# A change to a kernel

A Trainium2 kernel in Tile for eight cores. Each change is traced through the code before it is run; then its result is given, and at the end why.

## The inputs

From the reference program:

~~~python
kernel_name = 'mk_recurrent_d1_jaxref_r8_866521'
~~~

The reference program's inputs, by name, type and shape, before any split over the cores:

~~~text
L0_attn_x: bfloat16 [4, 1024, 128]
L0_attn_w_qkv: bfloat16 [384, 128]
L0_attn_b_qkv: bfloat16 [384]
L0_attn_w_lepe: bfloat16 [128, 1, 3]
L0_attn_b_lepe: bfloat16 [128]
L0_ffn_g_shared: bfloat16 [128]
L0_ffn_W1_s: bfloat16 [2, 128, 512]
L0_ffn_b1_s: bfloat16 [2, 512]
L0_ffn_W2_s: bfloat16 [2, 512, 128]
L0_ffn_b2_s: bfloat16 [2, 128]
L0_ffn_g_routed: bfloat16 [128]
L0_ffn_W1_r: bfloat16 [8, 128, 512]
L0_ffn_b1_r: bfloat16 [8, 512]
L0_ffn_W2_r: bfloat16 [8, 512, 128]
L0_ffn_b2_r: bfloat16 [8, 128]
L0_ffn_centroids: bfloat16 [128, 8]
~~~

## The kernel

This version passes the check below. Parts that the changes do not touch are left out, as marked.

~~~python
import numpy as np
import ml_dtypes
from contextlib import ExitStack
from concourse import bass, mybir
AF = mybir.ActivationFunctionType
ALU = mybir.AluOpType
AX = mybir.AxisListType
F32 = mybir.dt.float32
BF16 = mybir.dt.bfloat16
I32 = mybir.dt.int32
C = 128
NK = 8
NQ = 4
NH = 16
NG = 4
NR = 8
CAP = 64
SHIFT = 80.0
CAP_MAX = CAP + 0.5
RS_MAX = 2e31
AVW = 5
def input_shard_spec():
    return {"L0_attn_x": (("core_a", "core_b"), None, None)}
def _tables():
# ... lines 25 to 48 left out
    con = np.concatenate([np.eye(128), np.triu(np.ones((128, 128)), 1), np.tile(np.arange(1, CAP + 1), (128, 1))], axis=1)
    return out, ind, con.astype(ml_dtypes.bfloat16)
def kernel(tc, ins, outs):
# ... lines 52 to 58 left out
    def after(a, b):
        tc.add_manual_dep(a.ins, b.ins.name, mybir.DependencyInfo(mybir.DependencyClass.NoSync, mybir.DependencyReason.DATA), reason="order")
    def order(*insts):
        for a, b in zip(insts[1:], insts):
            after(a, b)
    pid = nc.sync.partition_id()
    half = pid % 2
    oth = 1 - half
    es = ExitStack()
    with es:
        P = es.enter_context(tc.sbuf_pool(name="const", bufs=1))
        W2 = es.enter_context(tc.sbuf_pool(name="work", bufs=2))
        PP = es.enter_context(tc.sbuf_pool(name="pp", bufs=6))
        PA = es.enter_context(tc.psum_pool(name="pa", bufs=1))
        es_ps = es.enter_context(ExitStack())
        PS = es_ps.enter_context(tc.psum_pool(name="ps", bufs=3))
        def sbank(shape, dt, name):
            return PS.tile(shape, dt, name=name, tag="s")
        def abank(shape, dt, name):
            return PA.tile(shape, dt, name=name, tag="a")
        def mbank(shape, dt, name):
            return PA.tile(shape, dt, name=name, tag="m")
        x_sb = P.tile([128, NK, C], BF16, name="x_sb")
        xf = x[0, :, :]
        nc.sync.dma_start(out=x_sb[:, 0:4, :], in_=xf[bass.ds(half * 512, 512), :].rearrange("(p t) c -> p t c", t=4))
        nc.sync.dma_start(out=x_sb[:, 4:8, :], in_=xf[bass.ds(oth * 512, 512), :].rearrange("(p t) c -> p t c", t=4))
        con = P.tile([128, 256 + CAP], BF16, name="con")
        nc.scalar.dma_start(out=con[:], in_=con_d[:, :])
        ident, tri, iota = con[:, 0:128], con[:, 128:256], con[:, 256:256 + CAP]
        wq_sb = P.tile([128, 3, C], BF16, name="wq_sb")
        nc.scalar.dma_start(out=wq_sb[:], in_=ins["L0_attn_w_qkv"][:, :].rearrange("(s p) c -> p s c", p=128))
        brow = P.tile([128, 256], BF16, name="brow")
        nc.vector.memset(brow[:], 0.0)
        nc.scalar.dma_start(out=brow[0:1, :], in_=ins["L0_attn_b_qkv"][0:256].unsqueeze(0))
        cent = P.tile([128, 8], BF16, name="cent")
        nc.scalar.dma_start(out=cent[:], in_=ins["L0_ffn_centroids"][:, :])
        vrow = P.tile([2, C], BF16, name="vrow")
        b1 = P.tile([64, 512], BF16, name="b1")
        nc.scalar.dma_start(out=b1[8:10, :], in_=ins["L0_ffn_b1_s"][:, :])
        nc.scalar.dma_start(out=vrow[0:1, :], in_=ins["L0_ffn_g_shared"][:].unsqueeze(0))
        nc.sync.dma_start(out=vrow[1:2, :], in_=ins["L0_ffn_g_routed"][:].unsqueeze(0))
        nc.sync.dma_start(out=b1[40:42, :], in_=ins["L0_ffn_b1_s"][:, :])
        w1 = P.tile([128, 10, 512], BF16, name="w1")
        w2 = P.tile([128, 10, 4, C], BF16, name="w2")
        nc.sync.dma_start(out=w1[:, 0:2, :], in_=ins["L0_ffn_W1_s"][:, :, :].rearrange("e c h -> c e h"))
        for j in range(2):
            nc.sync.dma_start(out=b1[32 * j:32 * j + 8, :], in_=ins["L0_ffn_b1_r"][:, :])
        tab = P.tile([128, 194], F32, name="tab")
        nc.sync.dma_start(out=tab[:], in_=tab_d[bass.ds(half, 1), :, :].rearrange("o p f -> (o p) f"))
        nc.sync.dma_start(out=w1[:, 2:6, :], in_=ins["L0_ffn_W1_r"][0:4, :, :].rearrange("e c h -> c e h"))
        nc.sync.dma_start(out=w1[:, 6:10, :], in_=ins["L0_ffn_W1_r"][4:8, :, :].rearrange("e c h -> c e h"))
        lrow = P.tile([128, 5], BF16, name="lrow")
        nc.sync.dma_start(out=lrow[:, 0:3], in_=ins["L0_attn_w_lepe"][:, 0, :])
        nc.sync.dma_start(out=lrow[:, 3:4], in_=ins["L0_attn_b_lepe"][:].unsqueeze(1))
        nc.sync.dma_start(out=lrow[:, 4:5], in_=ins["L0_attn_b_qkv"][256:384].unsqueeze(1))
        nc.sync.dma_start(out=w2[:, 0:2, :, :], in_=ins["L0_ffn_W2_s"][:, :, :].rearrange("e (k h) c -> h e k c", h=128))
        nc.sync.dma_start(out=w2[:, 2:10, :, :], in_=ins["L0_ffn_W2_r"][:, :, :].rearrange("e (k h) c -> h e k c", h=128))
        b2 = P.tile([128, C], BF16, name="b2")
        nc.gpsimd.memset(b2[:], 0.0)
        nc.sync.dma_start(out=b2[0:8, :], in_=ins["L0_ffn_b2_r"][:, :])
        nc.sync.dma_start(out=b2[8:10, :], in_=ins["L0_ffn_b2_s"][:, :])
        indt = P.tile([128, 512], BF16, name="indt")
        nc.gpsimd.memset(indt[:], 0.0)
        nc.sync.dma_start(out=indt[0:3, :], in_=ind_d[bass.ds(half, 1), :, :].rearrange("o p f -> (o p) f"))
        nc.scalar.preload_act_table_set("natural_log_exp_and_others")
        ones0 = P.tile([128, 128], BF16, name="ones0")
        nc.vector.memset(ones0[:], 0.0)
        nc.vector.memset(ones0[0:1, :], 1.0)
        ones = P.tile([128, 128], BF16, name="ones")
        nc.vector.memset(ones[:], 1.0)
        kaug = [P.tile([128, NK, 4, 32], BF16, name=f"kaug{g}") for g in range(NG)]
        qauga = P.tile([128, NG, NQ, 4, 32], BF16, name="qauga")
        qaug = [qauga[:, g, :, :, :] for g in range(NG)]
        kTa = P.tile([128, NG, NK, C], BF16, name="kTa")
        kT = [kTa[:, g, :, :] for g in range(NG)]
        qTa = P.tile([128, NG, 512], BF16, name="qTa")
        qT = [qTa[:, g, :] for g in range(NG)]
        sel = P.tile([128, NQ, NR, 128], BF16, name="sel")
        vaug = P.tile([128, NK, NH + AVW - 1, 9], BF16, name="vaug")
        gate = P.tile([128, NQ, 16], BF16, name="gate")
        gT = P.tile([128, NQ, C], BF16, name="gT")
        def zero(eng, ap):
            eng.memset(ap.bitcast(F32), 0.0)
        zero(nc.vector, sel[:].rearrange("p t e s -> p (t e s)"))
        for g in range(NG):
            nc.gpsimd.memset(qaug[g][:, :, :, 24:32], 0.0)
            nc.gpsimd.memset(kaug[g][:, :, :, 24:32], 1.0)
        nc.gpsimd.memset(gate[:], 1.0)
        nc.gpsimd.memset(vaug[:, :, 0:NH, 8:9], 1.0)
        nc.gpsimd.memset(vaug[:, :, NH:, :], 0.0)
        nc.gpsimd.memset(gT[:], 0.0)
        es_pe = ExitStack()
        es_pe.enter_context(tc.manual_schedule(engines={mybir.EngineType.PE}))
        q_bank = sbank([128, 2, NQ, C], F32, "q_ps")
        q_ps = q_bank[:, 0, :, :]
        def warm(n):
            for _ in range(n):
                i = nc.tensor.matmul(q_bank[:, 1, :, :], lhsT=ones[:], rhs=ones[:].unsqueeze(1).to_broadcast([128, 4, 128]), start=True, stop=True, skip_group_check=True)
            return i
        warm(6)
        xT_ps = abank([128, NQ, C], BF16, "xT_ps")
        for t in range(NQ):
            nc.tensor.transpose(xT_ps[:, t, :], x_sb[:, t, :], ident)
        xT = P.tile([128, NQ, C], BF16, name="xT")
        nc.scalar.copy(xT[:], xT_ps[:])
        wt_ps = mbank([128, 3, C], BF16, "wt_ps")
        for s in range(3):
            nc.tensor.transpose(wt_ps[:, s, :], wq_sb[:, s, :], ident)
        wT = P.tile([128, 384], BF16, name="wT")
        nc.scalar.copy(wT[:], wt_ps[:].rearrange("p s c -> p (s c)"))
        k_ps = sbank([128, NK, C], F32, "k_ps")
        for b in range(2):
            nc.tensor.matmul(k_ps[:, 4 * b:4 * b + 4, :], lhsT=ones0[:], rhs=brow[:, 128:256].unsqueeze(1).to_broadcast([128, 4, 128]), start=True, stop=False, skip_group_check=True)
        nc.tensor.matmul(q_ps, lhsT=ones0[:], rhs=brow[:, 0:128].unsqueeze(1).to_broadcast([128, 4, 128]), start=True, stop=False, skip_group_check=True)
        eps2 = float(np.finfo(np.float32).eps)
        st = P.tile([128, NK, 6], F32, name="st")
        sa = P.tile([128, 12], F32, name="sa")
        sd = P.tile([128, NK], F32, name="sd")
        sv = P.tile([128, NK], F32, name="sv")
        lnv = P.tile([128, 12], F32, name="lnv")
        r = P.tile([128, 12], F32, name="r")
        nb = P.tile([128, 12], F32, name="nb")
        xn = P.tile([128, NK, C], BF16, name="xn")
        xr = P.tile([128, NQ, C], BF16, name="xr")
        xnT = P.tile([128, NK, C], BF16, name="xnT")
        xrS = P.tile([128, NQ, C], BF16, name="xrS")
# ... lines 185 to 194 left out
        nc.scalar.activation(lnv[:], lnv[:], AF.Ln)
        nc.scalar.activation(r[:], lnv[:], AF.Exp, scale=-0.5)
        nb_i = nc.vector.scalar_tensor_tensor(out=nb[:], in0=sa[:], scalar=-0.5, in1=r[:], op0=ALU.mult, op1=ALU.mult)
        for t in range(NK):
            if t == 4:
                nc.gpsimd.tensor_scalar(out=xn[:, t, :], in0=x_sb[:, t, :], scalar1=r[:, t:t + 1], scalar2=nb[:, t:t + 1], op0=ALU.mult, op1=ALU.add)
            elif t < 4:
                xn_i = nc.vector.tensor_scalar(out=xn[:, t, :], in0=x_sb[:, t, :], scalar1=r[:, t:t + 1], scalar2=nb[:, t:t + 1], op0=ALU.mult, op1=ALU.add)
            else:
                nc.scalar.activation(xn[:, t, :], x_sb[:, t, :], AF.Identity, bias=nb[:, t:t + 1], scale=r[:, t:t + 1])
        for t in range(NQ):
            xr_last = nc.gpsimd.tensor_scalar(out=xr[:, t, :], in0=x_sb[:, t, :], scalar1=r[:, 8 + t:9 + t], scalar2=nb[:, 8 + t:9 + t], op0=ALU.mult, op1=ALU.add)
        warm(4)
        vt_ps = mbank([128, 2], BF16, "vt_ps")
        nc.tensor.transpose(vt_ps[:], vrow[:], ident[0:2, 0:2])
        fcols = P.tile([128, 2], F32, name="fcols")
        fc_i = nc.vector.tensor_copy(fcols[:], vt_ps[:])
        lg = mbank([128, 5, 8], F32, "lg")
        for t in range(NQ):
            nc.tensor.matmul(lg[:, t, :], lhsT=xT[:, t, :], rhs=cent[:], start=True, stop=True)
        nc.tensor.matmul(lg[:, 4, :], lhsT=ones[:], rhs=cent[:], start=True, stop=True)
        xt_ps = [sbank([128, 4, C], BF16, "xt_ps"), abank([128, 4, C], BF16, "xt_ps1")]
        for t in range(NK):
            nc.tensor.transpose(xt_ps[t // 4][:, t % 4, :], xn[:, t, :], ident)
        warm(2)
        xnT_i = nc.vector.tensor_copy(xnT[:, 0:4, :], xt_ps[0][:])
        xnT_a = nc.scalar.copy(xnT[:, 4:8, :], xt_ps[1][:])
        k_mm = []
        for t in range(4):
            nc.tensor.matmul(q_ps[:, t, :], lhsT=xnT[:, t, :], rhs=wT[:, 0:128], start=False, stop=True, skip_group_check=True)
        for t in range(NK):
            k_mm.append(nc.tensor.matmul(k_ps[:, t, :], lhsT=xnT[:, t, :], rhs=wT[:, 128:256], start=False, stop=True, skip_group_check=True))
        phk = P.tile([128, NK, NH, 8], F32, name="phk")
        phq = P.tile([128, NQ, NH, 8], F32, name="phq")
        ek = P.tile([128, NK, C], F32, name="ek")
        eq = P.tile([128, NQ, C], F32, name="eq")
        exps = []
        exps.append(nc.scalar.activation(eq[:], q_ps, AF.Exp))
        exps.append(nc.scalar.activation(ek[:], k_ps[:], AF.Exp))
        lcs = P.tile([128, 8], F32, name="lcs")
        sg = P.tile([128, NQ, 8], F32, name="sg")
        m8 = P.tile([128, NQ, 8], F32, name="m8")
        ss = P.tile([128, NQ], F32, name="ss")
        lt = P.tile([128, NQ, 8], F32, name="lt")
        mask = P.tile([128, NQ, 8], BF16, name="mask")
        posm = P.tile([128, NQ, 8], BF16, name="posm")
        d = [nb_i, fc_i, xn_i]
        d.append(nc.vector.tensor_copy(lcs[:], lg[:, 4, :]))
        d.append(nc.vector.tensor_tensor(out=lt[:], in0=lcs[:].unsqueeze(1).to_broadcast([128, NQ, 8]), in1=nb[:, 0:4].unsqueeze(2).to_broadcast([128, NQ, 8]), op=ALU.mult))
        d.append(nc.vector.tensor_tensor(out=sg[:], in0=lg[:, 0:4, :], in1=r[:, 0:4].unsqueeze(2).to_broadcast([128, NQ, 8]), op=ALU.mult))
        d.append(xnT_i)
        d.append(nc.vector.tensor_tensor(out=sg[:], in0=sg[:], in1=lt[:], op=ALU.add))
        sg_i = nc.scalar.activation(sg[:], sg[:], AF.Exp, scale=-1.0)
        order(xnT_a, sg_i, *exps)
        d.append(nc.vector.tensor_scalar_add(sg[:], sg[:], 1.0))
        d.append(nc.vector.reciprocal(sg[:], sg[:]))
        for t in range(NQ):
            d.append(nc.vector.max(out=m8[:, t, :], in_=sg[:, t, :]))
        d.append(nc.vector.tensor_tensor(out=mask[:], in0=sg[:], in1=m8[:, :, 1:2].to_broadcast([128, NQ, 8]), op=ALU.is_ge))
        xr_ps = abank([128, NQ, C], BF16, "xr_ps")
        for t in range(NQ):
            nc.tensor.transpose(xr_ps[:, t, :], xr[:, t, :], ident)
        d.append(nc.vector.tensor_scalar(out=xrS[:], in0=xr_ps[:], scalar1=fcols[:, 0:1], scalar2=None, op0=ALU.mult))
        pos_ps = mbank([128, NQ, 8], F32, "pos_ps")
        pos_i = nc.tensor.matmul(pos_ps[:], lhsT=tri, rhs=mask[:], start=True, stop=True)
        last_warm = warm(3)
        d.append(nc.vector.tensor_reduce(out=ss[:], in_=sg[:], axis=AX.X, op=ALU.add))
        d.append(nc.vector.reciprocal(ss[:], ss[:]))
        d.append(nc.vector.scalar_tensor_tensor(out=posm[:], in0=pos_ps[:], scalar=1.0, in1=mask[:], op0=ALU.add, op1=ALU.mult))
        def build_sel(o):
            return nc.vector.tensor_tensor(out=sel[:, o::2, :, CAP * o:CAP * o + CAP], in0=iota.unsqueeze(1).unsqueeze(1).to_broadcast([128, 2, NR, CAP]), in1=posm[:, o::2, :].unsqueeze(3).to_broadcast([128, 2, NR, CAP]), op=ALU.is_equal)
        nc.gpsimd.tensor_scalar_min(eq[:], eq[:], 1.0)
        nc.gpsimd.tensor_scalar_min(ek[:], ek[:], 1.0)
        d.append(nc.vector.scalar_tensor_tensor(out=phq[:].rearrange("p t h d -> p t (h d)"), in0=q_ps, scalar=1.0, in1=eq[:], op0=ALU.add, op1=ALU.max))
        d.append(build_sel(0))
        hts = [P.tile([128, 4, 512], BF16, name=f"ht{e}") for e in range(2)]
        htr = [P.tile([128, 4, 4 * CAP], BF16, name=f"htr{e}") for e in range(NR)]
        gelus = []
        def bias_mm(out, j, c, e, first=True):
            rs = slice(32 * j, 32 * j + 10)
            return nc.tensor.matmul(out, lhsT=b1[rs, 128 * c:128 * c + 128], rhs=ident[rs, 32 * j + e:32 * j + e + 1].to_broadcast([10, out.shape[-1]]), start=first, stop=False, tile_position=(32 * j, 0), skip_group_check=True)
        def up_bias(e, cp):
            hp = sbank([128, 2, 512], F32, "hp")
            for j in range(2):
                after(bias_mm(hp[:, j, :], j, 2 * cp + j, 8 + e), last_warm)
            return hp
        def up_mm(e, cp, hp):
            for j in range(2):
                c = 2 * cp + j
                nc.tensor.matmul(hp[:, j, :], lhsT=w1[:, e, 128 * c:128 * c + 128], rhs=xrS[:].rearrange("p t c -> p (t c)"), start=False, stop=True, skip_group_check=True)
            return hp
        def up_act(e, cp, hp):
            i = nc.scalar.activation(hts[e][:, 2 * cp:2 * cp + 2, :], hp[:], AF.Gelu)
            if not gelus:
                for x_ in exps:
                    after(i, x_)
            gelus.append(i)
        es_pe.close()
        es.enter_context(tc.manual_schedule(engines={mybir.EngineType.PE, mybir.EngineType.Activation}))
        xg = P.tile([128, NQ, NR, CAP], BF16, name="xg")
        def gather(t):
            o = CAP * (t % 2)
            xg_ps = (abank if t in (1, 2) else mbank)([128, NR, CAP], F32, "xg_ps")
            nc.tensor.matmul(xg_ps[:], lhsT=xr[:, t, :], rhs=sel[:, t, :, o:o + CAP], start=True, stop=True)
            if t in (1, 2):
                nc.scalar.activation(xg[:, t, :, :], xg_ps[:], AF.Copy, scale=fcols[:, 1:2])
            else:
                d.append(nc.vector.tensor_scalar(out=xg[:, t, :, :], in0=xg_ps[:], scalar1=fcols[:, 1:2], scalar2=None, op0=ALU.mult))
        up_act(0, 0, up_mm(0, 0, up_bias(0, 0)))
        up_act(0, 1, up_mm(0, 1, up_bias(0, 1)))
        d.append(build_sel(1))
        hp = up_bias(1, 0)
        gather(2)
        gather(0)
        up_act(1, 0, up_mm(1, 0, hp))
        gather(1)
        gather(3)
        bc0_ps = abank([128, 4], F32, "bc0_ps")
        for c in range(4):
            nc.tensor.matmul(bc0_ps[:, c:c + 1], lhsT=b1[0:8, 128 * c:128 * c + 128], rhs=ident[0:8, 0:1], start=True, stop=True)
        bcol0 = P.tile([128, 4], F32, name="bcol0")
        d.append(nc.vector.tensor_copy(bcol0[:], bc0_ps[:]))
        up_act(1, 1, up_mm(1, 1, up_bias(1, 1)))
        d.append(nc.vector.tensor_tensor(out=sg[:], in0=sg[:], in1=mask[:], op=ALU.mult))
        d.append(nc.vector.tensor_tensor(out=gate[:, :, 0:8], in0=sg[:], in1=ss[:].unsqueeze(2).to_broadcast([128, NQ, 8]), op=ALU.mult))
        d.append(nc.vector.scalar_tensor_tensor(out=phk[:].rearrange("p t h d -> p t (h d)"), in0=k_ps[:], scalar=1.0, in1=ek[:], op0=ALU.add, op1=ALU.max))
        order(*d)
        def up_routed(e):
            hp = sbank([128, 4, 4 * CAP], F32, "hr")
            for b in range((1, 1, 0, 0, 0, 0, 0, 0)[e]):
                nc.tensor.matmul(hp[:, 2 * (b % 2):2 * (b % 2) + 2, :], lhsT=ones[:], rhs=ones[:].unsqueeze(1).to_broadcast([128, 4, 128]), start=True, stop=True, skip_group_check=True)
            for j, c in ((0, 0), (1, 2), (0, 1), (1, 3)) if e else ():
                bias_mm(hp[:, c, :], j, c, e, c % 2 == 0)
            for c in range(4):
                nc.tensor.matmul(hp[:, c, :], lhsT=w1[:, 2 + e, 128 * c:128 * c + 128], rhs=xg[:, :, e, :], start=(e == 0), stop=True, skip_group_check=True)
            if e == 0:
                for c in range(4):
                    gelus.append(nc.scalar.activation(htr[e][:, c, :], hp[:, c, :], AF.Gelu, bias=bcol0[:, c:c + 1]))
            else:
                gelus.append(nc.scalar.activation(htr[e][:], hp[:], AF.Gelu))
        sqq = P.tile([128, NQ, NH, 8], F32, name="sqq")
        nq = P.tile([128, NQ, NH], F32, name="nq")
        nc.gpsimd.tensor_tensor(out=sqq[:], in0=phq[:], in1=phq[:], op=ALU.mult)
        for w in (4, 2):
            nc.gpsimd.tensor_tensor(out=sqq[:, :, :, 0:w], in0=sqq[:, :, :, 0:w], in1=sqq[:, :, :, w:2 * w], op=ALU.add)
        nc.gpsimd.tensor_tensor(out=nq[:], in0=sqq[:, :, :, 0], in1=sqq[:, :, :, 1], op=ALU.add)
        sqk = P.tile([128, NK, NH, 8], F32, name="sqk")
        nk = P.tile([128, NK, NH], F32, name="nk")
        mkb = P.tile([128, NH], BF16, name="mkb")
        up_routed(0)
        up_routed(1)
        nks = [nc.vector.tensor_tensor(out=sqk[:], in0=phk[:], in1=phk[:], op=ALU.mult),
             nc.vector.tensor_reduce(out=nk[:], in_=sqk[:], axis=AX.X, op=ALU.add),
             nc.vector.tensor_reduce(out=mkb[:], in_=nk[:].rearrange("p t h -> p h t"), axis=AX.X, op=ALU.max)]
        def norm_a():
            mk_ps = mbank([16, 128], BF16, "mk_ps")
            nc.tensor.transpose(mk_ps[:], mkb[:], ident)
            mkx = P.tile([16, 1], F32, name="mkx")
            i = nc.vector.tensor_reduce(out=mkx[:], in_=mk_ps[:], axis=AX.X, op=ALU.max)
            return [i, nc.vector.tensor_scalar(out=mkd[:], in0=ident[0:16, 0:16], scalar1=mkx[:], scalar2=1.01 / 8, op0=ALU.mult, op1=ALU.mult)]
        mkd = P.tile([16, 16], BF16, name="mkd")
        z = P.tile([128, NQ, NH], F32, name="z")
        y0 = P.tile([128, NQ, NH], F32, name="y0")
        yi = P.tile([128, NQ, NH], F32, name="yi")
        def norm_b():
            mb_ps = mbank([128, NH], F32, "mb_ps")
            nc.tensor.matmul(mb_ps[:], lhsT=ones[0:16, :], rhs=mkd[:], start=True, stop=True)
            return [nc.vector.tensor_tensor(out=z[:], in0=nq[:], in1=mb_ps[:].unsqueeze(1).to_broadcast([128, NQ, NH]), op=ALU.mult),
                    nc.vector.tensor_scalar(out=y0[:].bitcast(I32), in0=z[:].bitcast(I32), scalar1=0.5, scalar2=float(0x1FBD1DF5), op0=ALU.mult, op1=ALU.add),
                    nc.vector.reciprocal(yi[:], y0[:]),
                    nc.vector.tensor_tensor(out=yi[:], in0=yi[:], in1=z[:], op=ALU.mult),
                    nc.vector.tensor_tensor(out=y0[:], in0=y0[:], in1=yi[:], op=ALU.add)]
        def rope(ph, nt, tco, aug, is_q, g):
            src = ph[:, :, 4 * g:4 * g + 4, :]
            t1 = W2.tile([128, nt, 4, 8], F32, name=f"t1_{nt}")
            t2 = W2.tile([128, nt, 4, 8], F32, name=f"t2_{nt}")
# ... lines 371 to 383 left out
        def dve_k(g):
            return rope(phk, NK, 0, kaug[g], False, g)
        def dve_q(g):
            return rope(phq, NQ, 128, qaug[g], True, g)
        def dve_m(g):
            return nc.vector.tensor_scalar(out=qaug[g][:, :, :, 24], in0=y0[:, :, 4 * g:4 * g + 4], scalar1=-0.5, scalar2=SHIFT, op0=ALU.mult, op1=ALU.add)
        held = {}
        def bank_of(name, shape, dt, bank=mbank):
            if name not in held:
                held[name] = bank(shape, dt, name)
            return held[name]
        def pe_k(g, part, bank=mbank):
            ktp = bank_of(f"ktp{g}", [128, NK, C], BF16, bank)
            for t in range(4 * part, 4 * part + 4):
                nc.tensor.transpose(ktp[:, t, :], kaug[g][:, t, :, :].rearrange("p h d -> p (h d)"), ident)
            if part == 1:
                return nc.vector.tensor_copy(kT[g], ktp[:])
        def pe_q(g, bank=mbank):
            qtp = bank_of(f"qtp{g}", [128, NQ, C], BF16, bank)
            for t in range(NQ):
                nc.tensor.transpose(qtp[:, t, :], qaug[g][:, t, :, :].rearrange("p h d -> p (h d)"), ident)
            return nc.vector.tensor_copy(qT[g], qtp[:].rearrange("p t c -> p (t c)"))
        selT = P.tile([128, NQ, NR, 128], BF16, name="selT")
        def sel_trans(t, b):
            stp = bank_of(f"stp{t}", [128, NR, 128], BF16)
            for e in range(4 * b, 4 * b + 4):
                nc.tensor.transpose(stp[:, e, :], sel[:, t, e, :], ident)
            if b == 1:
                nc.vector.tensor_copy(selT[:, t, :, :], stp[:])
        yg = P.tile([128, NR, 2, C], BF16, name="yg")
        def down(e, tp, bank=mbank):
            y = bank_of(f"y{e // 2}", [128, 2, 2, C], F32, bank)
            for c in range(4):
                nc.tensor.matmul(y[:, e % 2, tp, :], lhsT=htr[e][:, c, 128 * tp:128 * tp + 128], rhs=w2[:, 2 + e, c, :], start=(c == 0), stop=(c == 3))
            if e % 2 == 1 and tp == 1:
                return nc.vector.tensor_copy(yg[:, e - 1:e + 1, :, :], y[:])
        vq, _ = dve_q(0)
        vk, _ = dve_k(0)
        up_routed(2)
        up_routed(3)
        na = norm_a()
        up_routed(4)
        up_routed(5)
        nb_ = norm_b()
        up_routed(6)
        up_routed(7)
        pe_k(0, 0, abank)
        kt_i = pe_k(0, 1, abank)
        dm = [dve_m(g) for g in range(NG)]
        dve_mark = pe_q(0)
        order(d[-1], *nks, *vq, *na, *vk, *nb_, dm[0], kt_i, dve_mark)
        xh = P.tile([128, NQ, C], F32, name="xh")
        wl = P.tile([128, 3, C], BF16, name="wl")
        vecT = P.tile([128, C], BF16, name="vecT")
        lep = P.tile([128, NQ, C], F32, name="lep")
        lepf = P.tile([128, NQ, C], F32, name="lepf")
        facc = P.tile([128, NQ, C], F32, name="facc")
        sh3 = P.tile([128, 2, C], BF16, name="sh3")
        def gate_sel():
            for o in range(2):
                part = sel[:, o::2, :, CAP * o:CAP * o + CAP]
                i = nc.gpsimd.tensor_tensor(out=part, in0=part, in1=gate[:, o::2, 0:8].unsqueeze(3).to_broadcast([128, 2, NR, CAP]), op=ALU.mult)
                after(i, marks[1])
        def gates():
            gp = mbank([16, NQ, C], BF16, "gp")
            for t in range(NQ):
                nc.tensor.transpose(gp[:, t, :], gate[:, t, :], ident)
            return nc.vector.tensor_copy(gT[0:16, :, :], gp[:])
        def xhat():
            for t in range(NQ):
                i = nc.gpsimd.tensor_scalar(out=xh[:, t, :], in0=x_sb[:, t, :], scalar1=r[:, t:t + 1], scalar2=nb[:, t:t + 1], op0=ALU.mult, op1=ALU.add)
                after(i, marks[1])
        def ffn_sum(t, part):
            fp = bank_of("fps", [128, NQ, C], F32)
            if part == 0:
                nc.tensor.matmul(fp[:, t, :], lhsT=gT[:, t, :], rhs=b2[:], start=True, stop=False)
            if part < 2:
                for c in range(4):
                    nc.tensor.matmul(fp[:, t, :], lhsT=hts[part][:, c, 128 * t:128 * t + 128], rhs=w2[:, part, c, :], start=False, stop=False)
            else:
                for e in range(4 * part - 8, 4 * part - 4):
                    nc.tensor.matmul(fp[:, t, :], lhsT=selT[:, t, e, :], rhs=yg[:, e, t // 2, :], start=False, stop=(e == NR - 1))
        def silu_a():
            nc.vector.tensor_tensor(out=facc[:], in0=held["fps"][:], in1=xh[:], op=ALU.add)
        def silu_b():
            sl = P.tile([128, NQ, C], F32, name="sl")
            nc.scalar.activation(sl[:], facc[:], AF.Tanh, scale=0.5)
            nc.vector.scalar_tensor_tensor(out=facc[:], in0=sl[:], scalar=1.0, in1=facc[:], op0=ALU.add, op1=ALU.mult)
            nc.vector.tensor_scalar(out=facc[:], in0=facc[:], scalar1=0.5, scalar2=None, op0=ALU.mult)
            nc.vector.tensor_tensor(out=lepf[:], in0=lep[:], in1=facc[:], op=ALU.mult)
            nc.vector.tensor_tensor(out=lepf[:], in0=lepf[:], in1=x_sb[:, 0:4, :], op=ALU.add)
        wlf = P.tile([128, 5], F32, name="wlf")
        wv = P.tile([128, 3, C], BF16, name="wv")
        vec = P.tile([128, C], BF16, name="vec")
        def lepe_w(last):
            i = nc.vector.tensor_copy(wlf[:], lrow[:])
            after(i, last)
            bl, bv = wlf[:, 3:4], wlf[:, 4:5]
            for d in range(3):
                nc.vector.tensor_scalar(out=wv[:, d, :], in0=wq_sb[:, 2, :], scalar1=wlf[:, d:d + 1], scalar2=None, op0=ALU.mult)
            after(nc.gpsimd.memset(vec[:], 0.0), marks[1])
            nc.vector.tensor_tensor(out=vec[:, 0:1], in0=bv, in1=wlf[:, 0:1], op=ALU.mult)
            nc.vector.tensor_tensor(out=vec[:, 1:2], in0=bv, in1=wlf[:, 2:3], op=ALU.mult)
            tmp = P.tile([128, 1], F32, name="ltmp")
            nc.vector.scalar_tensor_tensor(out=tmp[:], in0=wlf[:, 1:2], scalar=1.0, in1=bv, op0=ALU.add, op1=ALU.mult)
            nc.vector.tensor_tensor(out=vec[:, 2:3], in0=tmp[:], in1=bl, op=ALU.add)
            for i in (nc.gpsimd.tensor_copy(sh3[:, 0, 1:128], xnT[:, 3, 0:127]),
                      nc.gpsimd.tensor_copy(sh3[:, 1, 0:127], xnT[:, 0, 1:128]),
                      nc.gpsimd.tensor_tensor(out=sh3[:, 0, 0:1], in0=xnT[:, 7, 127:128], in1=tab[:, 192:193], op=ALU.mult),
                      nc.gpsimd.tensor_tensor(out=sh3[:, 1, 127:128], in0=xnT[:, 4, 0:1], in1=tab[:, 193:194], op=ALU.mult)):
                after(i, marks[1])
        def lepe_t():
            lp = mbank([128, 4, C], BF16, "lp")
            for d in range(3):
                nc.tensor.transpose(lp[:, d, :], wv[:, d, :], ident)
            nc.tensor.transpose(lp[:, 3, :], vec[:], ident)
            nc.vector.tensor_copy(wl[:], lp[:, 0:3, :])
            nc.vector.tensor_copy(vecT[:], lp[:, 3, :])
        def lepe(t):
            lps = bank_of("lps", [128, NQ, C], F32)
            left = sh3[:, 0, :] if t == 0 else xnT[:, t - 1, :]
            right = sh3[:, 1, :] if t == 3 else xnT[:, t + 1, :]
            nc.tensor.matmul(lps[:, t, :], lhsT=left, rhs=wl[:, 0, :], start=True, stop=False)
            nc.tensor.matmul(lps[:, t, :], lhsT=xnT[:, t, :], rhs=wl[:, 1, :], start=False, stop=False)
            nc.tensor.matmul(lps[:, t, :], lhsT=right, rhs=wl[:, 2, :], start=False, stop=False)
            nc.tensor.matmul(lps[:, t, :], lhsT=indt[:, 128 * t:128 * t + 128], rhs=vecT[:], start=False, stop=True)
            if t == 3:
                nc.vector.tensor_copy(lep[:], lps[:])
        def part(f, *a):
            return lambda: f(*a)
        def rope_after(f, g, i):
            v, _ = f(g)
            after(v[0], i)
        marks = []
        def k_then():
            i = pe_k(1, 1)
            marks.append(i)
            rope_after(dve_k, 2, i)
        def q_then():
            i = pe_q(1)
            rope_after(dve_q, 2, i)
        def gates_then():
            v, _ = dve_k(3)
            after(v[0], gates())
        def q_three():
            marks.append(dve_q(3)[1])
        def warm_m():
            mb = mbank([128, 512], F32, "warm")
            nc.tensor.matmul(mb[:], lhsT=ones[:], rhs=ones[:].unsqueeze(1).to_broadcast([128, 4, 128]), start=True, stop=True)
        def pair(f, *a):
            return [part(f, *a, 0), part(f, *a, 1)]
        chunks = [(pair(pe_k, 1)[:1] + [k_then], 2), ([q_then], 5), ([gates_then], 5), (pair(down, 0), 2),
                  (pair(down, 1) + [q_three], 2), (pair(pe_k, 2), 2), ([part(pe_q, 2), xhat], 5), (pair(down, 2), 2),
                  (pair(down, 3), 2), (pair(pe_k, 3) + [gate_sel], 2), ([lambda: lepe_w(pe_q(3))], 5), (pair(down, 4), 2),
                  (pair(down, 5), 2), ([lepe_t], 5), (pair(down, 6), 2), (pair(down, 7), 2)]
        chunks += [(pair(sel_trans, t), 2) for t in range(NQ)]
        chunks += [([part(lepe, t), part(lepe, t + 1)], 2) for t in (0, 2)]
        steps = [part(ffn_sum, t, q) for t in range(NQ) for q in range(4)]
        chunks += [(steps[i:i + 2], 2) for i in range(0, len(steps), 2)]
        chunks += [([silu_a], 5), ([silu_b], 5)]
        ov = out[:, :, :].rearrange("b s c -> (b s) c").rearrange("(r p t) c -> p r t c", r=8, t=4)
        es_ps.close()
        PS = es.enter_context(tc.psum_pool(name="ps2", bufs=2))
        W = 3
        mines = [P.tile([128, 2 * C + 2], BF16, name=f"mine{ph}") for ph in range(2)]
        everys = [P.tile([128, 8, 2 * C + 2], BF16, name=f"every{ph}") for ph in range(2)]
        rss = P.tile([128, 2, NG, 2, 4], F32, name="rss")
        bad = P.tile([128, 4], F32, name="bad")
        atta = P.tile([128, 2, 2, NH, 8], F32, name="atta")
        atts = [atta[:, ph, :, :, :] for ph in range(2)]
        def combine(ph, c0, c1):
            tl, cs = slice(2 * ph, 2 * ph + 2), slice(c0, c1)
            af = atts[ph].rearrange("p t h d -> p t (h d)")[:, :, cs]
            nc.vector.tensor_tensor(out=af, in0=af, in1=facc[:, tl, cs], op=ALU.mult)
            nc.vector.tensor_tensor(out=mines[ph][:, 0:2 * C].rearrange("p (t c) -> p t c", c=C)[:, :, cs], in0=af, in1=lepf[:, tl, cs], op=ALU.add)
        def send(ph, *cuts):
            every = everys[ph]
            with tc.collective(replica_groups=[list(range(8))], shared_outs=[every[:]], sems=1) as cc:
                (recv,) = cc.sems
                for c0, c1 in cuts:
                    cc.remote_dma_broadcast_einops(every[:, :, c0:c1], mines[ph][:, c0:c1], remote_sem=recv, repeat="R p c -> S p R c")
                cc.wait_inc(recv, 16 * len(cuts), acquire=[every[:]])
        def store(ph):
            nc.sync.dma_start(out=ov[:, :, 2 * ph:2 * ph + 2, :], in_=everys[ph][:, :, 0:2 * C].rearrange("p r (t c) -> p r t c", c=C))
# ... lines 568 to 571 left out
        GB = 2 * NK
        def qk(u):
            sc[u] = sbank([128, W, 2, 256], F32, "s")
            for j in range(2):
                for i, (ph, g, kp, h) in enumerate(units[u]):
                    hs = slice(32 * h, 32 * h + 32)
                    nc.tensor.matmul(sc[u][:, i, j, :], lhsT=kT[g][hs, 2 * kp + j, :], rhs=qT[g][hs, 256 * ph:256 * ph + 256], start=True, stop=True, tile_position=(32 * h, 0))
        def expo(u):
            n = len(units[u])
            pr[u] = PP.tile([128, W, 2, 256], BF16, name="p")
            i = nc.scalar.activation(pr[u][:, 0:n, :, :], sc[u][:, 0:n, :, :], AF.Exp)
            if u == 0:
                for x_ in gelus:
                    after(i, x_)
        def rescale(ph, g, done):
# ... lines 587 to 594 left out
            w = W2.tile([128, 2, 4, 8], F32, name="w")
# ... lines 596 to 602 left out
        def early_flags():
            i = nc.vector.tensor_reduce(out=bad[:, 1:2], in_=posm[:].rearrange("p t e -> p (t e)"), axis=AX.X, op=ALU.max)
            after(i, marks[0])
            nc.vector.tensor_reduce(out=bad[:, 2:3], in_=rss[:].rearrange("p a g t h -> p (a g t h)")[:, 0:8 * (2 * NG - 1)], axis=AX.X, op=ALU.max)
            nc.vector.tensor_scalar(out=bad[:, 2:3], in0=bad[:, 2:3], scalar1=RS_MAX, scalar2=None, op0=ALU.is_ge)
            nc.vector.tensor_scalar(out=bad[:, 1:2], in0=bad[:, 1:2], scalar1=CAP_MAX, scalar2=bad[:, 2:3], op0=ALU.is_gt, op1=ALU.max)
        def side(u):
            if u < len(chunks):
                for f in chunks[u][0]:
                    f()
            else:
                warm_m()
            if u + 1 == len(chunks):
                combine(0, 0, C)
                send(0, (0, 2 * C))
                store(0)
                combine(1, 0, 32 * len(ready))
        todo = []
        def values(u):
            wide = chunks[u][1] if u < len(chunks) else AVW
            todo.extend((W * u + i, u, i) for i in range(len(units[u])))
            while todo:
                b, v, i = todo.pop(0)
                ph, g, kp, h = banks[b]
                if b % GB == 0 and b:
                    avs[ph, g] = abank([128, 2, 4, AVW, 9], F32, "av")
                av = avs[ph, g]
                for j in range(2):
                    for t in range(2):
                        nc.tensor.matmul(av[:, t, h, 0:wide, :], lhsT=pr[v][:, i, j, 128 * t:128 * t + 128], rhs=vaug[:, 2 * kp + j, 4 * g + h:4 * g + h + wide, :], start=(b % GB == 0 and j == 0 and t == 0), stop=(kp == NK // 2 - 1 and j == 1), skip_group_check=True)
                if b % GB == GB - 1:
                    done = u >= len(chunks)
                    rescale(ph, g, done)
                    if ph == 1:
                        if not done:
                            ready.append(g)
                        if g == NG - 2:
                            early_flags()
                            send(1, (0, 96), (C, C + 96))
                    break
            if u + 1 < len(units):
                side(u)
        def v_half(b, bank):
            v_ps = bank([128, 4, C], F32, "v_ps")
            if b == 1:
                for _ in range(6):
                    nc.tensor.matmul(v_ps[:], lhsT=ones[:], rhs=ones[:].unsqueeze(1).to_broadcast([128, 4, 128]), start=True, stop=True, skip_group_check=True)
            for t in range(4):
                nc.tensor.matmul(v_ps[:, t, :], lhsT=xnT[:, 4 * b + t, :], rhs=wT[:, 256:384], start=True, stop=True, skip_group_check=True)
            i = nc.vector.tensor_copy(vaug[:, 4 * b:4 * b + 4, 0:NH, 0:8], v_ps[:].rearrange("p t (h d) -> p t h d", d=8))
            after(i, dve_mark)
            return i
        qk(0)
        qk(1)
        v_half(0, abank)
        v_i = v_half(1, mbank)
        for rest in (dve_k(1)[0], dve_q(1)[0]):
            after(rest[0], v_i)
        avs[0, 0] = abank([128, 2, 4, AVW, 9], F32, "av")
        for u in range(len(units)):
            expo(u)
            if u and u + 1 < len(units):
                qk(u + 1)
            if u:
                values(u - 1)
        values(len(units) - 1)
        send(1, (96, C), (C + 96, 2 * C + 2))
        store(1)
        fl_ps = mbank([1, 8], F32, "fl_ps")
        nc.tensor.matmul(fl_ps[:], lhsT=ones[:, 0:1], rhs=everys[1][:, :, 2 * C], start=True, stop=True)
        fli = P.tile([1, 1], F32, name="fli")
        nc.vector.tensor_reduce(out=fli[:], in_=fl_ps[:], axis=AX.X, op=ALU.add)
        redo = nc.values_load(fli[0:1, 0:1].bitcast(I32), min_val=0, max_val=0x7F800000)
        with tc.If(redo > 0, preferred_fallthrough_block=False):
            one = bass.ds
            xrR = P.tile([128, NQ, C], BF16, name="xrR")
            xr2_ps = abank([128, NQ, C], BF16, "xr2_ps")
            for t in range(NQ):
                nc.tensor.transpose(xr2_ps[:, t, :], xr[:, t, :], ident)
            nc.vector.tensor_scalar(out=xrR[:], in0=xr2_ps[:], scalar1=fcols[:, 1:2], scalar2=None, op0=ALU.mult)
            with tc.For_i(0, NQ, 1) as t:
                f2 = mbank([128, C], F32, "f2")
                nc.tensor.matmul(f2[:], lhsT=gT[:, one(t, 1), :].rearrange("p a c -> p (a c)"), rhs=b2[:], start=True, stop=False)
                for e in range(2):
                    for c in range(4):
                        nc.tensor.matmul(f2[:], lhsT=hts[e][:, c, one(128 * t, 128)], rhs=w2[:, e, c, :], start=False, stop=(e == 1 and c == 3))
                nc.vector.tensor_tensor(out=facc[:, one(t, 1), :], in0=f2[:].unsqueeze(1), in1=xh[:, one(t, 1), :], op=ALU.add)
            bc_ps = abank([128, 4, 8], BF16, "bc_ps")
            for c in range(4):
                nc.tensor.transpose(bc_ps[:, c, :], b1[0:8, 128 * c:128 * c + 128], ident[0:8, 0:8])
            bcol = P.tile([128, 4, 8], F32, name="bcol")
            nc.vector.tensor_copy(bcol[:], bc_ps[:])
            with tc.For_i(0, NR, 1) as e:
                hd = W2.tile([128, 4, 512], BF16, name="hd")
# ... lines 697 to 704 left out
                yw = W2.tile([128, NQ, C], F32, name="yw")
# ... lines 706 to 708 left out
            mx = P.tile([128, NQ, 4], F32, name="mx")
            acc = P.tile([128, 2, 4, 9], F32, name="acc")
            qz = P.tile([128, 4, 512], BF16, name="qz")
            nc.vector.memset(qz[:], 0.0)
            def q_again(g):
                qtp = abank([128, NQ, C], BF16, "qtp_r")
                for t in range(NQ):
                    nc.tensor.transpose(qtp[:, t, :], qauga[:, one(g, 1), t, :, :].rearrange("p a h d -> p (a h d)"), ident)
                for h in range(4):
                    hs = slice(32 * h, 32 * h + 32)
                    nc.vector.tensor_copy(qz[hs, h, :], qtp[hs, :, :].rearrange("p t c -> p (t c)"))
            with tc.For_i(0, NG, 1) as g:
# ... lines 721 to 730 left out
                with tc.For_i(0, 2, 1) as ph:
                    nc.vector.memset(acc[:], 0.0)
                    with tc.For_i(0, NK, 1) as kc:
                        av = abank([128, 2, 4, 9], F32, "av_r")
                        for h in range(4):
                            s_ps = sbank([128, 256], F32, "s_r")
                            nc.tensor.matmul(s_ps[:], lhsT=kTa[:, one(g, 1), one(kc, 1), :].rearrange("p a t c -> p (a t c)"), rhs=qz[:, h, one(256 * ph, 256)], start=True, stop=True)
                            p = PP.tile([128, 256], BF16, name="p_r")
# ... lines 739 to 742 left out
                    rs = W2.tile([128, 2, 4], F32, name="rs")
# ... lines 744 to 751 left out
~~~

## The check

Each version is built for the chip and then run in the instruction-level simulator with its race detector on. The run must end, and the outputs must be finite and agree with the reference within bounds. A version can fail by a data race, a semaphore race, a deadlock, NaN or inf, wrong values, a read of memory that it has not written, or a refusal by the build. The simulator fills memory that was never written with NaN and refuses most reads of bytes that still belong to an earlier tile. Tile gives a tile its slot at its first write; tiles of one tag take their slots in the order in which the code first writes them, while other ready work may be reordered; a deadlock over slots is found when the kernel is built.

## Change 1, to the kernel above

~~~diff
--- before.py
+++ after.py
@@ -89,6 +89,7 @@
         nc.scalar.dma_start(out=wq_sb[:], in_=ins["L0_attn_w_qkv"][:, :].rearrange("(s p) c -> p s c", p=128))
         brow = P.tile([128, 256], BF16, name="brow")
         nc.vector.memset(brow[:], 0.0)
+        nc.vector.memset(brow[0:2, :], 1.0)
         nc.scalar.dma_start(out=brow[0:1, :], in_=ins["L0_attn_b_qkv"][0:256].unsqueeze(0))
         cent = P.tile([128, 8], BF16, name="cent")
         nc.scalar.dma_start(out=cent[:], in_=ins["L0_ffn_centroids"][:, :])
@@ -123,7 +124,9 @@
         nc.scalar.preload_act_table_set("natural_log_exp_and_others")
         ones0 = P.tile([128, 128], BF16, name="ones0")
         nc.vector.memset(ones0[:], 0.0)
-        nc.vector.memset(ones0[0:1, :], 1.0)
+        nc.vector.memset(ones0[0:2, :], 1.0)
+        neg1 = P.tile([128, 1], F32, name="neg1")
+        nc.vector.memset(neg1[:], -1.0)
         ones = P.tile([128, 128], BF16, name="ones")
         nc.vector.memset(ones[:], 1.0)
         kaug = [P.tile([128, NK, 4, 32], BF16, name=f"kaug{g}") for g in range(NG)]
@@ -229,8 +232,18 @@
         ek = P.tile([128, NK, C], F32, name="ek")
         eq = P.tile([128, NQ, C], F32, name="eq")
         exps = []
-        exps.append(nc.scalar.activation(eq[:], q_ps, AF.Exp))
-        exps.append(nc.scalar.activation(ek[:], k_ps[:], AF.Exp))
+        exps.append(nc.scalar.activation(eq[:], q_ps, AF.Exp, bias=neg1[:]))
+        exps.append(nc.scalar.activation(ek[:], k_ps[:], AF.Exp, bias=neg1[:]))
+        def bias_mm(out, j, c, e, first=True):
+            rs = slice(32 * j, 32 * j + 10)
+            return nc.tensor.matmul(out, lhsT=b1[rs, 128 * c:128 * c + 128], rhs=ident[rs, 32 * j + e:32 * j + e + 1].to_broadcast([10, out.shape[-1]]), start=first, stop=False, tile_position=(32 * j, 0), skip_group_check=True)
+        def up_bias(e, cp):
+            hp = sbank([128, 2, 512], F32, "hp")
+            for j in range(2):
+                i = bias_mm(hp[:, j, :], j, 2 * cp + j, 8 + e)
+                if cp or e:
+                    after(i, last_warm)
+            return hp
         lcs = P.tile([128, 8], F32, name="lcs")
         sg = P.tile([128, NQ, 8], F32, name="sg")
         m8 = P.tile([128, NQ, 8], F32, name="m8")
@@ -257,27 +270,18 @@
         d.append(nc.vector.tensor_scalar(out=xrS[:], in0=xr_ps[:], scalar1=fcols[:, 0:1], scalar2=None, op0=ALU.mult))
         pos_ps = mbank([128, NQ, 8], F32, "pos_ps")
         pos_i = nc.tensor.matmul(pos_ps[:], lhsT=tri, rhs=mask[:], start=True, stop=True)
-        last_warm = warm(3)
+        hp00 = up_bias(0, 0)
+        last_warm = warm(2)
         d.append(nc.vector.tensor_reduce(out=ss[:], in_=sg[:], axis=AX.X, op=ALU.add))
         d.append(nc.vector.reciprocal(ss[:], ss[:]))
         d.append(nc.vector.scalar_tensor_tensor(out=posm[:], in0=pos_ps[:], scalar=1.0, in1=mask[:], op0=ALU.add, op1=ALU.mult))
         def build_sel(o):
             return nc.vector.tensor_tensor(out=sel[:, o::2, :, CAP * o:CAP * o + CAP], in0=iota.unsqueeze(1).unsqueeze(1).to_broadcast([128, 2, NR, CAP]), in1=posm[:, o::2, :].unsqueeze(3).to_broadcast([128, 2, NR, CAP]), op=ALU.is_equal)
-        nc.gpsimd.tensor_scalar_min(eq[:], eq[:], 1.0)
-        nc.gpsimd.tensor_scalar_min(ek[:], ek[:], 1.0)
-        d.append(nc.vector.scalar_tensor_tensor(out=phq[:].rearrange("p t h d -> p t (h d)"), in0=q_ps, scalar=1.0, in1=eq[:], op0=ALU.add, op1=ALU.max))
+        d.append(nc.vector.scalar_tensor_tensor(out=phq[:].rearrange("p t h d -> p t (h d)"), in0=eq[:], scalar=1.0, in1=q_ps, op0=ALU.min, op1=ALU.max))
         d.append(build_sel(0))
         hts = [P.tile([128, 4, 512], BF16, name=f"ht{e}") for e in range(2)]
         htr = [P.tile([128, 4, 4 * CAP], BF16, name=f"htr{e}") for e in range(NR)]
         gelus = []
-        def bias_mm(out, j, c, e, first=True):
-            rs = slice(32 * j, 32 * j + 10)
-            return nc.tensor.matmul(out, lhsT=b1[rs, 128 * c:128 * c + 128], rhs=ident[rs, 32 * j + e:32 * j + e + 1].to_broadcast([10, out.shape[-1]]), start=first, stop=False, tile_position=(32 * j, 0), skip_group_check=True)
-        def up_bias(e, cp):
-            hp = sbank([128, 2, 512], F32, "hp")
-            for j in range(2):
-                after(bias_mm(hp[:, j, :], j, 2 * cp + j, 8 + e), last_warm)
-            return hp
         def up_mm(e, cp, hp):
             for j in range(2):
                 c = 2 * cp + j
@@ -300,8 +304,13 @@
                 nc.scalar.activation(xg[:, t, :, :], xg_ps[:], AF.Copy, scale=fcols[:, 1:2])
             else:
                 d.append(nc.vector.tensor_scalar(out=xg[:, t, :, :], in0=xg_ps[:], scalar1=fcols[:, 1:2], scalar2=None, op0=ALU.mult))
-        up_act(0, 0, up_mm(0, 0, up_bias(0, 0)))
+        up_act(0, 0, up_mm(0, 0, hp00))
         up_act(0, 1, up_mm(0, 1, up_bias(0, 1)))
+        bc0_ps = abank([128, 4], F32, "bc0_ps")
+        for c in range(4):
+            nc.tensor.matmul(bc0_ps[:, c:c + 1], lhsT=b1[0:8, 128 * c:128 * c + 128], rhs=ident[0:8, 0:1], start=True, stop=True)
+        bcol0 = P.tile([128, 4], F32, name="bcol0")
+        d.append(nc.vector.tensor_copy(bcol0[:], bc0_ps[:]))
         d.append(build_sel(1))
         hp = up_bias(1, 0)
         gather(2)
@@ -309,15 +318,10 @@
         up_act(1, 0, up_mm(1, 0, hp))
         gather(1)
         gather(3)
-        bc0_ps = abank([128, 4], F32, "bc0_ps")
-        for c in range(4):
-            nc.tensor.matmul(bc0_ps[:, c:c + 1], lhsT=b1[0:8, 128 * c:128 * c + 128], rhs=ident[0:8, 0:1], start=True, stop=True)
-        bcol0 = P.tile([128, 4], F32, name="bcol0")
-        d.append(nc.vector.tensor_copy(bcol0[:], bc0_ps[:]))
         up_act(1, 1, up_mm(1, 1, up_bias(1, 1)))
+        d.append(nc.vector.scalar_tensor_tensor(out=phk[:].rearrange("p t h d -> p t (h d)"), in0=ek[:], scalar=1.0, in1=k_ps[:], op0=ALU.min, op1=ALU.max))
         d.append(nc.vector.tensor_tensor(out=sg[:], in0=sg[:], in1=mask[:], op=ALU.mult))
         d.append(nc.vector.tensor_tensor(out=gate[:, :, 0:8], in0=sg[:], in1=ss[:].unsqueeze(2).to_broadcast([128, NQ, 8]), op=ALU.mult))
-        d.append(nc.vector.scalar_tensor_tensor(out=phk[:].rearrange("p t h d -> p t (h d)"), in0=k_ps[:], scalar=1.0, in1=ek[:], op0=ALU.add, op1=ALU.max))
         order(*d)
         def up_routed(e):
             hp = sbank([128, 4, 4 * CAP], F32, "hr")
@@ -429,6 +433,9 @@
         up_routed(7)
         pe_k(0, 0, abank)
         kt_i = pe_k(0, 1, abank)
+        dummy = sbank([128, 512], F32, "dummy")
+        for _ in range(3):
+            nc.tensor.matmul(dummy[:], lhsT=ones[:], rhs=ones[:].unsqueeze(1).to_broadcast([128, 4, 128]), start=True, stop=True)
         dm = [dve_m(g) for g in range(NG)]
         dve_mark = pe_q(0)
         order(d[-1], *nks, *vq, *na, *vk, *nb_, dm[0], kt_i, dve_mark)
@@ -532,7 +539,7 @@
             nc.tensor.matmul(mb[:], lhsT=ones[:], rhs=ones[:].unsqueeze(1).to_broadcast([128, 4, 128]), start=True, stop=True)
         def pair(f, *a):
             return [part(f, *a, 0), part(f, *a, 1)]
-        chunks = [(pair(pe_k, 1)[:1] + [k_then], 2), ([q_then], 5), ([gates_then], 5), (pair(down, 0), 2),
+        chunks = [([warm_m], 5), (pair(pe_k, 1)[:1] + [k_then], 2), ([q_then], 5), ([gates_then], 5), (pair(down, 0), 2),
                   (pair(down, 1) + [q_three], 2), (pair(pe_k, 2), 2), ([part(pe_q, 2), xhat], 5), (pair(down, 2), 2),
                   (pair(down, 3), 2), (pair(pe_k, 3) + [gate_sel], 2), ([lambda: lepe_w(pe_q(3))], 5), (pair(down, 4), 2),
                   (pair(down, 5), 2), ([lepe_t], 5), (pair(down, 6), 2), (pair(down, 7), 2)]
@@ -644,17 +651,14 @@
                 side(u)
         def v_half(b, bank):
             v_ps = bank([128, 4, C], F32, "v_ps")
-            if b == 1:
-                for _ in range(6):
-                    nc.tensor.matmul(v_ps[:], lhsT=ones[:], rhs=ones[:].unsqueeze(1).to_broadcast([128, 4, 128]), start=True, stop=True, skip_group_check=True)
             for t in range(4):
                 nc.tensor.matmul(v_ps[:, t, :], lhsT=xnT[:, 4 * b + t, :], rhs=wT[:, 256:384], start=True, stop=True, skip_group_check=True)
             i = nc.vector.tensor_copy(vaug[:, 4 * b:4 * b + 4, 0:NH, 0:8], v_ps[:].rearrange("p t (h d) -> p t h d", d=8))
             after(i, dve_mark)
             return i
+        v_half(0, abank)
         qk(0)
         qk(1)
-        v_half(0, abank)
         v_i = v_half(1, mbank)
         for rest in (dve_k(1)[0], dve_q(1)[0]):
             after(rest[0], v_i)
~~~

### Trace

1. The hunks, in the diff's order.
 - `brow[0:2, :]` is set to 1.0 after the zero fill and before row 0's DMA.
 - `ones0[0:2, :]` becomes 1.0; new `neg1` is [128, 1] F32, filled with -1.0.
 - Both Exps take `bias=neg1[:]`; `bias_mm` and `up_bias` move up, and their `after` is guarded by `if cp or e`.
 - `hp00 = up_bias(0, 0)` (tag "s") comes before `warm(2)`, formerly `warm(3)`. Two gpsimd mins go; phq becomes min then max.
 - The bc0 block (tag "a") moves ahead of `build_sel(1)`; phk is rewritten and precedes the sg and gate products.
 - `dummy` (tag "s", 2 KiB) gets three matmuls.
 - `chunks` gains a leading `([warm_m], 5)`.
 - `v_half` loses six warm matmuls; `v_half(0, abank)` precedes `qk(0)`.

2. Arithmetic. With `lhsT=ones0[:]`, contraction rows 0 and 1 weigh 1 and all others 0, so each column gets brow[0] + brow[1] = bias + 1. The later `start=False` matmuls add the projection, so `q_ps` holds q + 1 and `k_ps` holds k + 1. The Trainium skill gives ACTIVATE as func(scale * in + bias), so `eq` = exp(q + 1 - 1). The new phq is max(min(exp(q), 1), q + 1); the old one was max(q + 1, min(exp(q), 1)). The values agree up to fp32 rounding. The same holds for phk with `k_ps`.

3. Could row 1 be lost, or could the 1 reach V? The three writes to `brow` overlap in row 0, so Tile orders memset, memset, DMA; the DMA names only `brow[0:1, :]`, so row 1 keeps 1.0. V uses `wT[:, 256:384]` with no `brow` term. The printed lines read `ones0` only in the three bias matmuls. Lines 185 to 194 are unseen.

4. Operands. `scalar_tensor_tensor` has `in0=eq[:]` in SBUF and `in1=q_ps` in PSUM, one PSUM tensor. Shapes are [128, 4, 128] for q and [128, 8, 128] for k, matching the rearranged outputs. `neg1` is written by its memset well before the Exps. With the mins gone, ACT writes `eq` and DVE reads it directly, a dependency Tile records.

5. Python names. `up_bias(0, 0)` runs before `last_warm` exists, but with cp = 0 and e = 0 the guard skips the name. Calls (0,1), (1,0) and (1,1) come after its assignment. `b1`, `ident` and `sbank` are defined earlier.

6. Does `hp00` deadlock over slots? Tag "s" has three slots, held by `q_bank`, `k_ps` and `xt_ps`. `q_bank` is still written by the following `warm(2)` in fixed PE order, so waiting for its slot would be a cycle. Slots come from a free pool, however, and `xt_ps` has its last reader in `xnT_i`. In `d`, `xnT_i` precedes the sg sum, hence mask, hence `pos_i`, which stands just before `hp00` on PE. A slot is free.

7. Following the tag: `up_bias(0, 1)` takes `q_bank`'s slot after phq, which needs `posm` and `eq` and nothing later on PE. `up_bias(1, 0)` reuses hp00's slot after the first Gelu, whose matmuls precede it. `up_bias(1, 1)` reuses that of (0,1). `k_ps` stays until phk, which follows gather(3)'s copy; no tile above needs that slot.

8. Does `warm(2)` destroy hp00's partial sum? `first_mm` clears one 2 KiB bank. warm writes `q_bank[:, 1]`, a bank of a live different tile; hp00 keeps its two banks, and `up_mm` accumulates onto the bias.

9. Tag "a" around bc0: xr_ps, bc0_ps, xg_ps (t = 2), xg_ps (t = 1). bc0 waits for the xrS copy, already early in `d`. gather(2) waits for the `bcol0` copy, which stands after `build_sel(0)` and before `build_sel(1)` and needs only the four bc0 matmuls ahead on PE. gather(1) needs `build_sel(1)`, which needs no later PE work. No loop forms. `bcol0` is still written before `up_routed(0)` reads it.

10. `order(*d)` now ends in gate. phk follows gather(3)'s copy and precedes gate, and `nks` follows `d[-1]`, consistent with its read of phk.

11. `dummy`: `PS` is still the "ps" pool there, since `es_ps.close()` comes later. Seven earlier hr tiles precede hr7, so a slot opens after a Gelu that needs only earlier PE work. Nothing reads it, just as nothing reads `warm_m`'s tile. The matmuls write 512 F32 columns, one bank.

12. The inserted chunk delays each side job by one unit; could `qk` be traced before its `kT` or `qT` is written? side(u) runs inside values(u), in loop trip u + 1, after qk(u + 2). The unit lists are not printed; GB = 16 and W = 3, with ph outermost, as sending ph 0 first implies. Group 1 starts at bank 16, in unit 5: qk(5) runs in trip 4. `k_then` is now chunk 1 and `q_then` chunk 2, so they run in trips 2 and 3. That is in time, with no trip to spare.

13. Group 2 starts at bank 32, unit 10: qk(10) runs in trip 9. `pe_k` 2 is chunk 6 and `pe_q` 2 chunk 7, trips 7 and 8. Again exactly in time. Group 3, bank 48, unit 16: qk(16) is in trip 15, with chunks 10 and 11 in trips 11 and 12.

14. The tail: 16 + 4 + 2 + 8 + 2 = 32 chunks become 33. Bank 95, the end of ph 1 group 1, is in unit 31, so `done` is False (31 < 33) and ready = [0, 1]. side(32) finishes `silu_b`, then `combine(0, 0, C)`, send, and `combine(1, 0, 64)`. Group 2 ends at bank 111, unit 37, with done True, and send(1) follows send(0). No group falls between the old and new ends. The inside of `rescale` is left out.

15. Width 5 at u = 0 reaches vaug column 4g + h + 5, at most 20 = NH + AVW - 1; av is 1440 bytes, inside one bank. Its first matmul alone has start=True, as before.

16. `v_half(0, abank)` before `qk(0)`: the "a" order stays ktp0, v_ps, av. It waits for `kt_i`, whose transposes are earlier on PE. The removed warm matmuls hit slices that the `start=True` matmuls overwrite, and carried no wait.

17. Weighing: no fault stands. The riskiest access is qk(5) reading `kT[1]` and `qT[1]` after the one-unit delay; it is closed by `q_then` in chunk 2, traced in trip 3 before qk(5) in trip 4. The slot for `hp00` comes second, closed by `xnT_i`. The forecast is a pass.

Verdict before the run: it passes the check (chance of passing: 87 in 100).

### Result

The version passed the check.

## Why change 1 passed

A near version deadlocked:

~~~text
concourse.bass_interp.DeadlockException: Deadlock detected!
Tile ktp1_665 (needed by I-666, InstMatmult from kernel.py::402) is waiting for a slot of tag 'm' of pool 'pa' (bufs=1); all of that tag's slots are held by y0_635.
If the tiles on a line above must be live at the same time, raise bufs= for their tag or give some of them another tag.
Core 0, ins I-667, InstMatmult from kernel.py::402 deadlocked waiting for instruction I-666, InstMatmult from kernel.py::402 to start in instruction I-667
Core 0, ins I-668, InstMatmult from kernel.py::402 deadlocked waiting for instruction I-667, InstMatmult from kernel.py::402 to start in instruction I-668
[cut]
~~~

From that version to this one:

~~~diff
--- before.py
+++ after.py
@@ -540,5 +540,5 @@
         def pair(f, *a):
             return [part(f, *a, 0), part(f, *a, 1)]
-        chunks = [(pair(down, 0), 2), (pair(pe_k, 1)[:1] + [k_then], 2), ([q_then], 5), ([gates_then], 5),
+        chunks = [([warm_m], 5), (pair(pe_k, 1)[:1] + [k_then], 2), ([q_then], 5), ([gates_then], 5), (pair(down, 0), 2),
                   (pair(down, 1) + [q_three], 2), (pair(pe_k, 2), 2), ([part(pe_q, 2), xhat], 5), (pair(down, 2), 2),
                   (pair(down, 3), 2), (pair(pe_k, 3) + [gate_sel], 2), ([lambda: lepe_w(pe_q(3))], 5), (pair(down, 4), 2),
~~~

The easiest place to break was the order of `chunks`, because tag `m` has one slot (`PA` is opened with `bufs=1`). `down(0)` and `down(1)` share one tile, `y0`, through `bank_of(f"y{e // 2}", ...)`. Its only reader is the `yg` copy, issued when `e % 2 == 1 and tp == 1`, that is, in the last part of `down(1)`. Until then no other `m` tile can be given a slot, and PE runs in the written order.

The near version put `pair(down, 0)` first, followed by `pair(pe_k, 1)[:1]`. The message says the rest: `ktp1_665` waits for a slot of tag 'm' held by `y0_635`. The matmuls of `down(1)` that would finish `y0` stand behind `ktp1`'s transposes on PE, so the slot never comes free.

This version puts `([warm_m], 5)` in front and returns `(pair(down, 0), 2)` to its place directly before `(pair(down, 1) + [q_three], 2)`. Between these two chunks only `expo`, `qk` and `values` are traced, and the PSUM tiles they show have tags `s` and `a`; `q_three` comes after both parts of `down(1)`. By the trace's unit count, `rescale(0, 0, ...)` also falls there (bank 15, unit 5); its lines are left out, and the pass shows that it does not block. The tile of `warm_m` is a fresh one with one matmul and no later access. The unchanged kernel had the same adjacency. The message shows the one slot of tag `m` held by `y0`; that a tile keeps its slot until its last access is Tile's rule.

On a chip. No chip run of this version is shown, and a pass in the simulator leaves that open.

The trace in hindsight. The forecast was right, but no step tests what the near version broke: steps 12 and 13 follow the `chunks` delay only to `kT` and `qT`, and step 11 mentions `warm_m`'s tile only as unread. Which `m` tile is live between `down(0)` and `down(1)` was not asked, so step 17's riskiest access is incomplete. Step 16 passes over one point: the first of the removed warm matmuls was the first write of the `v_ps` of `v_half(1, mbank)`, which takes tag `m`'s slot after `qtp0`; that first write now falls on the first V matmul, and in both versions `qk(0)`, ahead of it on PE, reads the `qT` that `qtp0`'s copy writes, so PE has already waited for that copy. The counts hold: 33 chunks, `q_then` in trip 3 before qk(5) in trip 4, 1440 bytes, bank 111 in unit 37. Steps 12 to 14 lean on the unprinted unit list, step 14 also on `rescale`, step 3 on lines 185 to 194. The pass settles the slot doubts of steps 6, 7, 9 and 11 for this build.

To carry over. When side jobs that share a one-slot PSUM tag are reordered on an engine with a fixed order, check for each tile kept across jobs (here `y0` over two `down` calls) that no other tile of that tag is first written between its first write and its last reader.
